# Forward pass of a graph network over 1250 nodes and 21250 edges

A Trainium2 kernel in Tile, and a series of changes to it. Each change is traced through the code, then its result is given.

The kernel turns 21250 edges into a 1250 by 1250 count matrix by matmuls of one-hot blocks in PSUM, then runs several graph layers on it, first with fp16 pairs (`split`) and, under `tc.If(again > 0)`, again in fp32. In the split path each `build(i)` is a generator that yields once for every new `S[b]`, and at each yield the host code advances `background()`, which emits the weight and feature cuts, `gate_rows` and the `project` matmuls. These generators run while the program is being built, so they decide which instructions are written and in what order. The ten `G` tiles of 520 columns are filled in the halves `GA` and `GB` by the `scalar_tensor_tensor` held in `late`, which `project` calls one tile behind its matmuls. Waits between engines and DMA queues follow from that written order of reads and writes, and slots come from tagged pools.

## The inputs

The reference program's inputs, by name, type and shape:

~~~text
x: float32 [1250, 1024]
src: int32 [21250]
dst: int32 [21250]
L0_gnn_qmask: float32 [50, 60, 2]
L0_gnn_W1: float32 [1024, 512]
L0_gnn_b1: float32 [512]
L0_gnn_gate_w: float32 [4, 1024, 1]
L0_gnn_gate_b: float32 [4, 1]
L1_gnn_W_self0: float32 [1024, 1024]
L1_gnn_W_neigh0: float32 [1024, 1024]
L1_gnn_b0: float32 [1024]
L1_gnn_W_self1: float32 [1024, 1024]
L1_gnn_W_neigh1: float32 [1024, 1024]
L1_gnn_b1: float32 [1024]
L2_gnn_W: float32 [1024, 1024]
L2_gnn_a: float32 [1, 2048]
L3_gnn_W: float32 [1024, 1024]
L3_gnn_b: float32 [1024]
~~~

## The kernel

This version passes the check below. Parts that the changes do not touch are left out, as marked.

~~~python
import math
from contextlib import ExitStack
import concourse.bass as bass
import concourse.tile as tile
from concourse import mybir
F32 = mybir.dt.float32
F16 = mybir.dt.float16
BF16 = mybir.dt.bfloat16
I32 = mybir.dt.int32
U8 = mybir.dt.uint8
AF = mybir.ActivationFunctionType
OP = mybir.AluOpType
AX = mybir.AxisListType
PSUM = bass.MemoryType.PSUM
DRAM = bass.MemoryType.DRAM
P = 128
N = 1250
D = 1024
H = 512
E = 21250
EB = 125
NB = 170
NT = 10
KD = 8
NK = 4
SZ = [min(P, N - P * i) for i in range(NT)]
OFF = [P * i for i in range(NT)]
CH = [(0, 384, 0, 3), (384, 384, 3, 6), (768, 482, 6, 10)]
FW = 209
SUB = 64
GA = (0, 260)
GB = (260, 520)
HALF = [(0, 5, 0, 640), (5, 10, 640, 610)]
EG = [(0, 4, 0, 512, 2), (4, 8, 512, 512, 2), (8, 10, 1024, 226, 4)]
HC = [(0, 342), (342, 342), (684, 341)]
EPS = 1e-5
BG0, BG1, BG2, BG3, BG4, BG5, BG6 = 20, 3, 3, 1, 8, 1000, 1
class Scales:
    def __init__(self, split):
        p = (lambda e: 2.0 ** e) if split else (lambda e: 1.0)
        self.x = p(8)
        self.w = p(10)
        self.g = p(8)
        self.m = p(8)
        self.n = p(10)
        self.h = p(7)
        self.y = p(7)
        self.h2 = p(8)
        self.e = p(9)
        self.z = p(7)
class Net:
    def __init__(self, tc, a, split):
        self.tc, self.nc, self.a, self.split = tc, tc.nc, a, split
        self.s = Scales(split)
        self.parts = (0, 1) if split else (0,)
        self.nflag = 0
    def pair(self, pool, shape, tag, name):
        if self.split:
            return pool.tile([P, 2] + shape, F16, tag=tag, name=name)
        return pool.tile([P, 1] + shape, F32, tag=tag, name=name)
    def terms(self, lf, rf):
        if not self.split:
            return [(lf(0), rf(0))]
        return [(lf(0), rf(0)), (lf(0), rf(1)), (lf(1), rf(0))]
    def product(self, ps, terms, first=True, last=True):
        n = len(terms)
        for t, (l, r) in enumerate(terms):
            self.nc.tensor.matmul(ps, l, r, start=(first and t == 0), stop=(last and t == n - 1))
    def flag(self, sz):
        if not self.split:
            return None
        c = self.nflag
        self.nflag += 1
        assert c < self.FL.shape[1]
        return self.FL[:sz, c:c + 1]
    def cut(self, dst, src, scale, sz, watch=False, act_scale=None):
        nc = self.nc
        if not self.split:
            nc.vector.tensor_scalar(dst(0), src, scale, None, op0=OP.mult)
            return
        if isinstance(scale, float):
            nc.scalar.activation(dst(0), src, AF.Copy, scale=scale)
        else:
            nc.scalar.activation(dst(0), src, AF.Identity, scale=scale)
        nc.vector.scalar_tensor_tensor(dst(1), src, scale, dst(0), op0=OP.mult, op1=OP.subtract,
                                       accum_out=self.flag(sz) if watch else None)
    def setup(self, ctx):
        nc, tc = self.nc, self.tc
        self.cp = ctx.enter_context(tc.tile_pool(name="cp", bufs=1))
        self.pp = ctx.enter_context(tc.tile_pool(name="pp", bufs=6, space=PSUM))
        self.dp = ctx.enter_context(tc.tile_pool(name="dp", bufs=1, space=DRAM))
        cp = self.cp
        self.identf = cp.tile([P, P], F32, name="identf")
        jp = cp.tile([P, P], I32, name="jp")
        nc.gpsimd.iota(jp, pattern=[[1, P]], base=0, channel_multiplier=-1)
        nc.vector.tensor_scalar(self.identf, jp, 0.0, None, op0=OP.is_equal)
        self.ident = self.identf
        if self.split:
            self.ident = cp.tile([P, P], F16, name="ident")
            nc.vector.tensor_copy(self.ident, self.identf)
        self.epsc = cp.tile([P, 1], F32, name="epsc")
        nc.vector.memset(self.epsc, EPS)
        self.gb = cp.tile([P, NK], F32, name="gb")
        nc.sync.dma_start(self.gb, bass.AP(tensor=self.a["gate_b"].tensor, offset=0, ap=[[0, P], [1, NK]]))
        self.b0 = cp.tile([P, KD], F32, name="b0")
        nc.sync.dma_start(self.b0, self.a["b0"].rearrange("(m p) -> p m", p=P))
        if self.s.h != 1.0:
            nc.vector.tensor_scalar(self.b0, self.b0, self.s.h, None, op0=OP.mult)
        self.deg = cp.tile([P, NT], F32, name="deg")
        nc.vector.memset(self.deg, 1.0)
        self.al = cp.tile([P, NT], F32, name="al")
        self.ar = cp.tile([P, NT], F32, name="ar")
        nc.vector.memset(self.al, 0.0)
        nc.vector.memset(self.ar, 0.0)
        self.vars = cp.tile([P, 3, NT], F32, name="vars")
        nc.vector.memset(self.vars, 1.0)
        if self.split:
            self.FL = cp.tile([P, 128], F32, name="FL")
            nc.vector.memset(self.FL, 0.0)
        fc = F16 if self.split else F32
        self.Cd = self.dp.tile([N, N], fc, name="Cd")
        self.CTd = self.dp.tile([N, N], fc, name="CTd")
        self.RAd = self.dp.tile([N, H], F32, name="RAd")
        self.X1d = self.dp.tile([N, D], F32, name="X1d")
        self.X2d = self.dp.tile([N, D], F32, name="X2d")
        self.X3d = self.dp.tile([N, D], F32, name="X3d")
        self.ctp = ctx.enter_context(tc.tile_pool(name="ctp", bufs=1 if self.split else 2))
        self.rowp = ctx.enter_context(tc.tile_pool(name="rowp", bufs=2))
    def ps(self, name="ps"):
        return self.pp.tile([P, 512], F32, tag="ps", name=name)
    def tp(self, shape, dt, name="tp"):
        return self.pp.tile(shape, dt, tag="tp", name=name, bufs=2)
    def row(self, cols, name):
        nc = self.nc
        t = self.rowp.tile([P, N], F32, tag="row", name=name)
        for i0 in range(0, NT, 4):
            i1 = min(NT, i0 + 4)
            ps = self.tp([P, 512], F32, "prow")
            for i in range(i0, i1):
                nc.tensor.transpose(ps[:, (i - i0) * P:(i - i0) * P + SZ[i]],
                                    cols[i].to_broadcast([SZ[i], P]), self.identf[:SZ[i], :SZ[i]])
            e = min(N, i1 * P)
            nc.vector.tensor_copy(t[:, i0 * P:e], ps[:, :e - i0 * P])
        return t
    def load_b(self, name, n, tag="row"):
        t = self.rowp.tile([P, n], F32, tag=tag, name=name)
        ap = self.a[name]
        self.nc.sync.dma_start(t, bass.AP(tensor=ap.tensor, offset=ap.offset, ap=[[0, P], [1, n]]))
        return t
    def edges(self, bp):
        nc = self.nc
        ei = bp.tile([EB, 2, NB], I32, name="ei")
        nc.sync.dma_start(ei[:, 1], self.a["dst"])
        nc.sync.dma_start(ei[:, 0], self.a["src"])
        self.ef = bp.tile([EB, 2, NB], F32, name="ef")
        nc.vector.tensor_copy(self.ef, ei)
        w = FW + 1 if self.split else NT * P
        self.iota = bp.tile([P, w], F16, name="iota")
        nc.gpsimd.iota(self.iota, pattern=[[1, w]], base=0, channel_multiplier=0,
                       allow_small_or_imprecise_dtypes=True)
    def counts_banded(self, bp):
        nc, tc = self.nc, self.tc
        self.edges(bp)
        src, dst = self.ef[:, 0], self.ef[:, 1]
        r = bp.tile([EB, NB], F32, name="er")
        v = bp.tile([EB, NB], F32, name="ev")
        g = bp.tile([EB, NB], F32, name="eg")
        nc.vector.tensor_copy(r, src)
        nc.vector.memset(v, 1.0)
        for f in range(1, 6):
            nc.vector.tensor_scalar(g, src, float(FW * f), None, op0=OP.is_ge)
            nc.vector.scalar_tensor_tensor(r, g, -float(FW), r, op0=OP.mult, op1=OP.add)
            nc.vector.scalar_tensor_tensor(v, g, 16.0 ** f - 16.0 ** (f - 1), v, op0=OP.mult, op1=OP.add)
        over = bp.tile([P, 1], F32, name="over")
        nc.vector.memset(over, -(2.0 ** 24 - 1) * 2.0 ** 20)
        self.degs = self.cp.tile([P, 2, NT], F32, name="degs")
        nc.vector.memset(self.degs, 0.5)
        bands = []
        for n0 in range(0, N, SUB):
            n1 = min(N, n0 + SUB)
            lo, hi = ((n * E / N, 4.75 * math.sqrt(2e4 * n / N * (1 - n / N))) for n in (n0, n1))
            bands.append((n0, n1, max(0, math.floor((lo[0] - lo[1]) / EB)),
                          min(NB, math.ceil((hi[0] + hi[1]) / EB))))
        width = max(hi - lo for _, _, lo, hi in bands)
        iota2 = bp.tile([EB, width, SUB], F16, name="iota2")
        nc.gpsimd.iota(iota2, pattern=[[0, width], [1, SUB]], base=0, channel_multiplier=0,
                       allow_small_or_imprecise_dtypes=True)
        self.CT = self.ctp.tile([P, NT, N], F16, tag="ct", name="CT")
        S, targets, rows = {}, {}, {}
        def prepare(u):
            if u >= len(bands):
                return
            n0, n1, lo, hi = bands[u]
            nb, w = hi - lo, n1 - n0
            dsh = bp.tile([EB, width], F32, tag="dsh", name="dsh", bufs=2)
            nc.vector.tensor_scalar(dsh[:, :nb], dst[:, lo:hi], -float(n0), None, op0=OP.add)
            drep = bp.tile([EB, width, SUB], F16, tag="drep", name="drep", bufs=2)
            nc.scalar.activation(drep[:, :nb], dsh[:, :nb, None].to_broadcast([EB, nb, SUB]), AF.Copy)
            t = bp.tile([EB, width, SUB], BF16, tag="W", name="W", bufs=3)
            nc.vector.tensor_tensor(t[:, :nb], drep[:, :nb], iota2[:, :nb], op=OP.is_equal)
            targets[u] = t
        per = P // SUB
        for u in range(per):
            prepare(u)
        def build(i):
            sz = SZ[i]
            ps = self.ps("psC")
            for u in range(per * i, min(per * (i + 1), len(bands))):
                n0, n1, lo, hi = bands[u]
                r0, r1 = n0 - OFF[i], n1 - OFF[i]
                t = targets.pop(u)
                for b in range(lo, hi):
                    if b not in S:
                        S[b] = bp.tile([EB, FW], BF16, tag="S", name="S", bufs=14)
                        nc.vector.tensor_scalar(S[b], self.iota[:EB, :FW], r[:, b:b + 1], v[:, b:b + 1],
                                                op0=OP.is_equal, op1=OP.mult)
                        yield
                    nc.tensor.matmul(ps[r0:r1, :FW], t[:, b - lo, :r1 - r0], S[b], start=(b == lo),
                                     stop=(b == hi - 1))
                prepare(u + per)
            v32 = bp.tile([P, FW], I32, name="v32", tag="v32", bufs=2)
            nib = bp.tile([P, 2, FW], I32, name="nib", tag="nib", bufs=2)
            c16 = bp.tile([P, 6 * FW], F16, name="c16", tag="c16", bufs=2)
            nc.scalar.activation(v32[:sz], ps[:sz, :FW], AF.Copy)
            nc.scalar.activation(nib[:sz, 0].bitcast(F32), ps[:sz, :FW], AF.Relu, bias=over[:sz], scale=2.0 ** 20,
                                 accum_out=self.flag(sz))
            nc.vector.tensor_scalar(nib[:sz, 0], v32[:sz], 0x0F0F0F, None, op0=OP.bitwise_and)
            nc.vector.tensor_scalar(nib[:sz, 1], v32[:sz], 4, 0x0F0F0F, op0=OP.logical_shift_right,
                                    op1=OP.bitwise_and)
            out = c16.rearrange("p (b q c) -> p q b c", b=3, q=2)
            byt = nib.bitcast(U8).rearrange("p q (c b) -> p q b c", b=4)
            for q in range(2):
                nc.scalar.activation(out[:sz, q], byt[:sz, q, :3], AF.Copy, accum_out=self.degs[:sz, q, i:i + 1])
            nc.gpsimd.dma_start(self.Cd[OFF[i]:OFF[i] + sz, :], c16[:sz, :N])
            rows[i] = c16
        def turn(i):
            sz, c16 = SZ[i], rows.pop(i)
            for j0, j1 in ((0, 8), (8, 10)):
                t = self.tp([P, 8, P], F16, "tpC")
                for j in range(j0, j1):
                    nc.tensor.transpose(t[:SZ[j], j - j0, :sz], c16[:sz, OFF[j]:OFF[j] + SZ[j]],
                                        self.ident[:sz, :sz])
                full = [j for j in range(j0, j1) if SZ[j] == P]
                nc.scalar.activation(self.CT[:, full[0]:full[-1] + 1, OFF[i]:OFF[i] + sz],
                                     t[:, :len(full), :sz], AF.Copy)
                if j1 == NT:
                    nc.scalar.activation(self.CT[:SZ[9], 9, OFF[i]:OFF[i] + sz], t[:SZ[9], 9 - j0, :sz],
                                         AF.Copy)
        return build, turn
    def counts_general(self, bp):
        nc = self.nc
        self.edges(bp)
        src, dst = self.ef[:, 0], self.ef[:, 1]
        cs = [(0, 418), (418, 416), (834, 416)]
        for i in range(NT):
            ps = [self.ps(f"psC{c}") for c in range(3)]
            for b in range(NB):
                s = bp.tile([EB, N], BF16, tag="S", name="S", bufs=3)
                w = bp.tile([EB, P], BF16, tag="W", name="W", bufs=3)
                nc.vector.tensor_scalar(s, self.iota[:EB, :N], src[:, b:b + 1], None, op0=OP.is_equal)
                nc.vector.tensor_scalar(w[:, :SZ[i]], self.iota[:EB, OFF[i]:OFF[i] + SZ[i]], dst[:, b:b + 1],
                                        None, op0=OP.is_equal)
                for c, (o, n) in enumerate(cs):
                    nc.tensor.matmul(ps[c][:SZ[i], :n], w[:, :SZ[i]], s[:, o:o + n], start=(b == 0),
                                     stop=(b == NB - 1))
            cr = bp.tile([P, N], F32, tag="cr", name="cr", bufs=2)
            for c, (o, n) in enumerate(cs):
                nc.vector.tensor_copy(cr[:SZ[i], o:o + n], ps[c][:SZ[i], :n])
            nc.vector.reduce_sum(self.deg[:SZ[i], i:i + 1], cr[:SZ[i]], axis=AX.X)
            nc.sync.dma_start(self.Cd[OFF[i]:OFF[i] + SZ[i], :], cr[:SZ[i]])
            for j in range(NT):
                t = self.tp([P, P], F32, "tpC")
                nc.tensor.transpose(t[:SZ[j], :SZ[i]], cr[:SZ[i], OFF[j]:OFF[j] + SZ[j]],
                                    self.identf[:SZ[i], :SZ[i]])
                ct = bp.tile([P, P], F32, tag="ctt", name="ctt", bufs=3)
                nc.vector.tensor_copy(ct[:SZ[j], :SZ[i]], t[:SZ[j], :SZ[i]])
                nc.sync.dma_start(self.CTd[OFF[j]:OFF[j] + SZ[j], OFF[i]:OFF[i] + SZ[i]], ct[:SZ[j], :SZ[i]])
    def ct(self, j):
        if self.split:
            return self.CT[:SZ[j], j]
        t = self.ctp.tile([P, N], F32, tag="ct", name="ctj")
        self.nc.sync.dma_start(t[:SZ[j]], self.CTd[OFF[j]:OFF[j] + SZ[j], :])
        return t[:SZ[j]]
    def ct3(self, j):
        t = self.ct(j)
        if not self.split:
            self.nc.vector.tensor_add(t[:, OFF[j]:OFF[j] + SZ[j]], t[:, OFF[j]:OFF[j] + SZ[j]],
                                      self.identf[:SZ[j], :SZ[j]])
        return t
    def c(self, d):
        if self.split:
            return self.C[:SZ[d], d]
        t = self.ctp.tile([P, N], F32, tag="ct", name="cd")
        self.nc.sync.dma_start(t[:SZ[d]], self.Cd[OFF[d]:OFF[d] + SZ[d], :])
        return t[:SZ[d]]
    def load_counts(self, d, name, plus=False):
        nc = self.nc
        t = self.ctp.tile([P, NT, N], F16, tag="ct", name=name)
        for j in range(NT):
            nc.sync.dma_start(t[:SZ[j], j], d[OFF[j]:OFF[j] + SZ[j], :])
        if plus:
            for j in range(NT):
                nc.vector.tensor_add(t[:SZ[j], j, OFF[j]:OFF[j] + SZ[j]], t[:SZ[j], j, OFF[j]:OFF[j] + SZ[j]],
                                     self.ident[:SZ[j], :SZ[j]])
        return t
    def refine(self, y, d, pool, name):
        nc = self.nc
        t = pool.tile(list(y.shape), F32, name=name, tag=name)
        nc.vector.tensor_mul(t, y, y)
        nc.vector.tensor_mul(t, t, d)
        nc.vector.tensor_scalar(t, t, -0.5, 1.5, op0=OP.mult, op1=OP.add)
        nc.vector.tensor_mul(y, y, t)
    def degrees(self):
        nc, cp, s = self.nc, self.cp, self.s
        if self.split:
            nc.vector.tensor_add(self.deg, self.degs[:, 0], self.degs[:, 1])
        d1 = cp.tile([P, NT], F32, name="d1")
        nc.vector.tensor_scalar(d1, self.deg, 1.0, None, op0=OP.max)
        self.dinv1 = cp.tile([P, NT], F32, name="dinv1")
        nc.vector.reciprocal(self.dinv1, d1)
        dis = cp.tile([P, NT], F32, name="dis")
        nc.scalar.activation(dis, self.dinv1, AF.Sqrt)
        self.refine(dis, d1, cp, "nr")
        d3 = cp.tile([P, NT], F32, name="d3")
        nc.vector.tensor_scalar(d3, self.deg, 1.0, None, op0=OP.add)
        i3 = cp.tile([P, NT], F32, name="i3")
        nc.vector.reciprocal(i3, d3)
        self.dinv3 = cp.tile([P, NT], F32, name="dinv3")
        nc.scalar.activation(self.dinv3, i3, AF.Sqrt)
        self.refine(self.dinv3, d3, cp, "nr")
        def scaled(x, f, name):
            t = cp.tile([P, NT], F32, name=name)
            nc.vector.tensor_scalar(t, x, f, None, op0=OP.mult)
            return t
        self.disg = scaled(dis, s.g, "disg")
        self.diso = scaled(dis, 1.0 / (s.g * s.m), "diso")
        self.dinvy = scaled(self.dinv1, 1.0 / s.y, "dinvy")
        self.d3n = scaled(self.dinv3, s.n, "d3n")
        self.d3z = scaled(self.dinv3, s.z / s.n, "d3z")
    def norm(self, r, sz, pool, stat=None):
        nc = self.nc
        st = pool.tile([P, 2, 6], F32, tag="st", name="st", bufs=2)
        for c in range(2):
            nc.vector.bn_stats(st[:sz, c], r[:sz, c * 512:(c + 1) * 512])
        mean, y = self.moments(st, sz, pool, stat)
        nc.vector.tensor_scalar(r[:sz], r[:sz], mean, y, op0=OP.subtract, op1=OP.mult)
    def moments(self, st, sz, pool, stat):
        nc = self.nc
        mv = pool.tile([P, 2], F32, tag="mv", name="mv", bufs=2)
# ... lines 350 to 352 left out
        q = pool.tile([P, 4], F32, tag="q", name="q", bufs=2)
# ... lines 354 to 360 left out
        return mv[:sz, 0:1], y
    def transposed(self, src, i, dst):
        nc, sz = self.nc, SZ[i]
        nb = 8 if self.split else 4
        for p in self.parts:
            for m0 in range(0, KD, nb):
                t = self.tp([P, nb, P], F16 if self.split else F32, "tpX")
                for m in range(nb):
                    nc.tensor.transpose(t[:, m, :sz], src[:sz, p, (m0 + m) * P:(m0 + m + 1) * P],
                                        self.ident[:sz, :sz])
                nc.vector.tensor_copy(dst(p, m0, m0 + nb), t[:, :, :sz])
    def weight_rows(self, name, k, pool, tag, watch=True):
        nc = self.nc
        st = self.rp.tile([P, D], F32, tag="r", name="wst")
        nc.sync.dma_start(st, self.a[name][k * P:(k + 1) * P, :])
        w = self.pair(pool, [D], tag, f"w_{name}")
        self.cut(lambda p: w[:, p], st, self.s.w, P, watch=watch)
        return w
    def weight_cols(self, name, m, pool, tag):
        nc = self.nc
        st = self.rp.tile([P, KD, P], F32, tag="r", name="wst")
        nc.sync.dma_start(st, self.a[name][:, m * P:(m + 1) * P].rearrange("(k p) n -> p k n", p=P))
        w = self.pair(pool, [KD, P], tag, f"w_{name}")
        self.cut(lambda p: w[:, p].rearrange("p k n -> p (k n)"), st.rearrange("p k n -> p (k n)"), self.s.w, P,
                 watch=True)
        return w
    def layer0(self, ctx):
# ... lines 388 to 390 left out
        cb = left.enter_context(tc.tile_pool(name="cb", bufs=1))
        gp = right.enter_context(tc.tile_pool(name="gp", bufs=NT, side="right"))
        mp = [right.enter_context(tc.tile_pool(name="mp0", bufs=NT, side="right"))]
        if self.split:
            build, turn = self.counts_banded(cb)
        else:
            self.counts_general(cb)
        bp_ctx = ExitStack()
        bp = bp_ctx.enter_context(tc.tile_pool(name="bp", bufs=1, side="right"))
        self.staged = 0
        def stage(shape, name):
            self.staged += 1
            if self.staged % 7 < 4:
                return bp.tile(shape, F32, name=name, tag="st", bufs=4)
            return mp[0].tile(shape, F32, name=name, tag="mt", bufs=3)
        xT = {(h, k): self.pair(bp, [640], f"xT{h}{k}", "xTp") for h in range(2) for k in range(KD)}
        W1U = self.pair(bp, [KD, 8 + H], "W1U", "W1U")
        V = bp.tile([P, 4, 8], F32, name="V")
        bS = bp.tile([P, 8 + H], F32, name="bS")
        b1c = bp.tile([P, 4], F32, name="b1c")
        us = bp.tile([P, 72], F32, name="us")
        nc.scalar.dma_start(V, a["V"].rearrange("(t p) v -> p t v", p=P))
        nc.scalar.dma_start(bS[:, 8:], bass.AP(tensor=a["b1h"].tensor, offset=0, ap=[[0, P], [1, H]]))
        nc.scalar.dma_start(b1c, a["b1h"].rearrange("(t p) -> p t", p=P))
        def load_w1(k):
            ws = stage([P, H], "w1")
            nc.sync.dma_start(ws, a["W1"][k * P:(k + 1) * P, :])
            return lambda: self.cut(lambda p: W1U[:, p, k, 8:], ws, s.w, P)
        def load_x(h, k):
            _, _, c0, w = HALF[h]
            st = stage([P, 640], "xs")
            nc.sync.dma_start(st[:, :w], a["xT"][k * P:(k + 1) * P, c0:c0 + w])
            return lambda: self.cut(lambda p: xT[h, k][:, p, :w], st[:, :w], s.x, P)
        def loads():
            todo = [(load_w1, (k,)) for k in range(KD)] + [(load_x, (h, k)) for h in range(2) for k in range(KD)]
            ready = []
            for f, args in todo:
                if len(ready) == 7:
                    yield ready.pop(0)
                ready.append(f(*args))
            yield from ready
        w1t = {}
        for c in range(2):
            for t in range(4):
                w1t[c, t] = mp[0].tile([P, 512], F32, name="w1t", tag="M0")
                nc.sync.dma_start(w1t[c, t], a["W1T"][t * P:(t + 1) * P, c * 512:(c + 1) * 512])
        def gate_rows():
            ut = [mp[0].tile([8, 512], F32, name="ut", tag="mt", bufs=3) for c in range(2)]
            ub = mp[0].tile([8, 1], F32, name="ub", tag="qb", bufs=2 * NT)
            for c in range(2):
                ps = self.ps("put")
                for t in range(4):
                    nc.tensor.matmul(ps[:8], V[:, t], w1t[c, t], start=(t == 0), stop=(t == 3))
                nc.scalar.activation(ut[c], ps[:8], AF.Copy)
            ps = self.ps("pub")
            for t in range(4):
                nc.tensor.matmul(ps[:8, :1], V[:, t], b1c[:, t:t + 1], start=(t == 0), stop=(t == 3))
            nc.scalar.activation(ub, ps[:8, :1], AF.Copy)
            pu = self.ps("pu")
            for k in range(KD):
                nc.tensor.transpose(pu[:, k * 8:k * 8 + 8], ut[k // 4][:, (k % 4) * P:(k % 4 + 1) * P],
                                    self.identf[:8, :8])
            nc.tensor.transpose(pu[:, 64:72], ub.to_broadcast([8, P]), self.identf[:8, :8])
            nc.vector.tensor_copy(us, pu[:, :72])
            nc.vector.tensor_copy(bS[:, :8], us[:, 64:72])
            if self.split:
                self.cut(lambda p: W1U[:, p, :, :8], us[:, :64].rearrange("p (k v) -> p k v", v=8), s.w, P)
            else:
                nc.vector.tensor_copy(W1U[:, 0, :, :8], us[:, :64].rearrange("p (k v) -> p k v", v=8))
        G = [gp.tile([P, 8 + H], F32, tag="G", name="G") for _ in range(NT)]
        Gp = {}
        def project(c0, c1, tiles):
            late = None
            for i in tiles:
                ps = self.ps("psx")
                sz, o = SZ[i], ps[:SZ[i], :c1 - c0]
                h = i // 5
                q = OFF[i] - HALF[h][2]
                for k in range(KD):
                    self.product(o, self.terms(lambda p: xT[h, k][:, p, q:q + sz], lambda p: W1U[:, p, k, c0:c1]),
                                 k == 0, k == KD - 1)
                    if k == 2 and late:
                        late()
                    yield
                late = lambda i=i, sz=sz, o=o: nc.vector.scalar_tensor_tensor(
                    G[i][:sz, c0:c1], o, 1.0 / (s.x * s.w), bS[:sz, c0:c1], op0=OP.mult, op1=OP.add)
            late()
        def split_g(part):
            c0, c1 = (GA, GB)[part]
            for i in range(NT):
                t = self.pair(self.gp2 if part else gp, [c1 - c0], f"Gp{part}", f"Gp{part}")
                self.cut(lambda p: t[:SZ[i], p], G[i][:SZ[i], c0:c1], self.disg[:SZ[i], i:i + 1], SZ[i])
                Gp[part, i] = t
        def gates(k):
            row = self.row([G[i][:SZ[i], k:k + 1] for i in range(NT)], "prow")
            qb = []
            for j in range(NT):
                q = mp[0].tile([P, 1], F32, tag="qb", name="qb", bufs=2 * NT)
                nc.vector.tensor_add(q[:SZ[j]], G[j][:SZ[j], 4 + k:5 + k], self.gb[:SZ[j], k:k + 1])
                qb.append(q)
            return row, qb
        def matrix(k, h, row, qb):
            _, _, c0, w = HALF[h]
            out = []
            for j in range(NT):
                sz = SZ[j]
                t = mp[0].tile([P, 640], F32, tag="mt", name="mt", bufs=3)
                nc.scalar.activation(t[:sz, :w], row[:sz, c0:c0 + w], AF.Tanh, bias=qb[j][:sz])
                m = self.pair(mp[h], [640], f"M{h}", f"M{h}")
                if self.split:
                    nc.vector.scalar_tensor_tensor(t[:sz, :w], t[:sz, :w], s.m, self.ct(j)[:, c0:c0 + w],
                                                   op0=OP.mult, op1=OP.mult)
                    nc.scalar.activation(m[:sz, 0, :w], t[:sz, :w], AF.Copy)
                    nc.vector.tensor_sub(m[:sz, 1, :w], t[:sz, :w], m[:sz, 0, :w])
                else:
                    nc.vector.tensor_mul(m[:sz, 0, :w], t[:sz, :w], self.ct(j)[:, c0:c0 + w])
                out.append(m)
            return out
        ld = loads()
        first = next(ld)
        if not self.split:
            for i in range(NT):
                nc.gpsimd.dma_start(self.RAd[OFF[i]:OFF[i] + SZ[i], :], a["x"][OFF[i]:OFF[i] + SZ[i], :H])
            gate_rows()
            first()
            for f in ld:
                f()
        else:
            def cuts(n):
                for _ in range(n):
                    f = next(ld, None)
                    if f:
                        f()
                    yield
            def copies():
                for i in range(NT):
                    nc.gpsimd.dma_start(self.RAd[OFF[i]:OFF[i] + SZ[i], :], a["x"][OFF[i]:OFF[i] + SZ[i], :H])
            def background():
                for _ in range(BG0):
                    yield
                first()
                for _ in cuts(7):
                    for _ in range(BG1):
                        yield
                gate_rows()
                for _ in cuts(8):
                    for _ in range(BG2):
                        yield
                pr = project(*GA, range(NT))
                for u, _ in enumerate(pr):
                    if u < 8 * BG3:
                        next(x1)
                    yield
                yield from project(*GB, range(NT))
            x1 = cuts(100)
            bg = background()
            n = 0
            for i in range(NT):
                for u, _ in enumerate(build(i)):
                    if i and u == BG4:
                        turn(i - 1)
                    n += 1
                    for _ in range(1 if n < BG5 else BG6):
                        next(bg, None)
            copies()
            turn(NT - 1)
            for j in range(NT):
                nc.gpsimd.dma_start(self.CTd[OFF[j]:OFF[j] + SZ[j], :], self.CT[:SZ[j], j])
        if not self.split:
            for _ in project(*GA, range(NT)):
                pass
        self.degrees()
        row, qb = gates(0)
        M = [None, None]
# ... lines 565 to 567 left out
        for _ in bg if self.split else project(*GB, range(NT)):
            pass
        for i in range(NT):
            nc.gpsimd.dma_start(self.RAd[OFF[i]:OFF[i] + SZ[i], :], G[i][:SZ[i], 8:], accum_op=OP.add)
        bp_ctx.close()
        left.close()
        self.rp = ctx.enter_context(tc.tile_pool(name="rp", bufs=4))
        self.hlp = ctx.enter_context(tc.tile_pool(name="hlp", bufs=2))
        self.s1 = ctx.enter_context(tc.tile_pool(name="s1", bufs=NT))
        mp.append(right.enter_context(tc.tile_pool(name="mp1", bufs=NT, side="right", reuse_waits="tile")))
        self.gp2 = right.enter_context(tc.tile_pool(name="gp2", bufs=NT, side="right"))
        if not self.split:
            M[0] = matrix(0, 0, row, qb)
        M[1] = matrix(0, 1, row, qb)
# ... lines 582 to 584 left out
        st0 = self.cp.tile([P, NT, 3, 6], F32, name="st0")
        for k in range(NK):
            last = k == NK - 1
            if k == 1:
                for i in range(NT):
                    r = self.rp.tile([P, H], F32, tag="r", name="ra")
                    nc.sync.dma_start(r[:SZ[i]], self.RAd[OFF[i]:OFF[i] + SZ[i], :])
                    nc.vector.bn_stats(st0[:SZ[i], i, 0], r[:SZ[i]])
            if last:
                for i in range(NT):
                    r = self.rp.tile([P, H], F32, tag="r", name="xh")
# ... lines 596 to 637 left out
    def close0(self, i, G, st, b1r):
        nc, s, sz = self.nc, self.s, SZ[i]
        rows = slice(OFF[i], OFF[i] + sz)
        r = self.rp.tile([P, D], F32, tag="r", name="r0")
# ... lines 642 to 650 left out
    def slot(self, shape, name):
        return self.pair(self.s1, shape, "s1", name)
    def layer1a(self, X1):
        nc, tc, s = self.nc, self.tc, self.s
        with tc.tile_pool(name="big", bufs=1, side="right") as big:
            XT = self.pair(big, [KD, N], "XT", "XT")
            ZT = self.pair(big, [KD, N], "ZT", "ZT")
# ... lines 658 to 661 left out
            for m in range(KD):
                ws = self.weight_cols("Ws0", m, self.s4, "s4")
                wn = self.weight_cols("Wn0", m, self.s4, "s4")
                for o, w, i0, i1 in CH:
# ... lines 666 to 669 left out
                    t = self.tmp.tile([P, 512], F32, tag="tmp", name="th")
# ... lines 671 to 678 left out
    def gather_t(self, X, ct, row, dst, kind):
        nc = self.nc
        ms = [(0, 1)] + [(m,) for m in range(2, KD)]
        for grp in ms:
# ... lines 683 to 690 left out
            for m in grp:
                for c, (o, w, i0, i1) in enumerate(CH):
                    t = self.tmp.tile([P, 512], F32, tag="tmp", name="tz")
# ... lines 694 to 703 left out
    def layer1b(self, hT):
# ... lines 705 to 707 left out
        Y = []
# ... lines 709 to 717 left out
        UA = self.attention_rows()
        Ws = [self.weight_rows("Ws1", k, s5, "s5") for k in range(KD)]
        XT = []
        pend = None
        for i in range(NT):
            sz = SZ[i]
            rows = slice(OFF[i], OFF[i] + sz)
            r = self.rp.tile([P, D], F32, tag="r", name="r1")
# ... lines 726 to 747 left out
            for u, dst in ((0, self.al), (1, self.ar)):
                junk = self.tmp.tile([P, D], BF16, tag="tmp", name="junk")
# ... lines 750 to 755 left out
    def attention_rows(self):
        nc = self.nc
        a2 = [self.rowp.tile([P, D], F32, tag="row", name=f"a2{u}") for u in range(2)]
        for u in range(2):
            nc.sync.dma_start(a2[u], bass.AP(tensor=self.a["a2"].tensor, offset=u * D, ap=[[0, P], [1, D]]))
        cols = self.cp.tile([P, 2, KD], F32, name="uac")
        for k in range(KD):
            st = self.rp.tile([P, D], F32, tag="r", name="w2st")
            nc.sync.dma_start(st, self.a["W2"][k * P:(k + 1) * P, :])
            for u in range(2):
                junk = self.tmp.tile([P, D], BF16, tag="tmp", name="junk")
                nc.vector.scalar_tensor_tensor(junk, st, 1.0, a2[u], op0=OP.mult, op1=OP.mult,
                                               accum_out=cols[:, u, k:k + 1])
        UA = []
        for u in range(2):
            t = self.rowp.tile([P, D], F32, tag="row", name=f"ua{u}")
# ... lines 772 to 779 left out
    def layer2(self, XT):
        nc, tc, s = self.nc, self.tc, self.s
        s5 = self.s5
        W = [self.weight_rows("W2", k, *((self.s4, "s4") if k < 4 else (s5, "s5"))) for k in range(KD)]
# ... lines 784 to 786 left out
        nar = self.cp.tile([P, 2, NT], F32, name="nar")
        nc.vector.tensor_scalar(nar[:, 0], self.ar, -1.0, None, op0=OP.mult)
        nc.vector.tensor_scalar(nar[:, 1], self.ar, -0.1, None, op0=OP.mult)
        ET = {}
        def weights(g):
            _, _, c0, w, per = EG[g]
            for d in range(NT):
                sz = SZ[d]
                if d % per == 0:
                    t = (s5.tile([P, per, 2, w], F16, tag="s5", name="ET") if self.split else
                         s5.tile([P, per, 1, w], F32, tag="s5", name="ET"))
                ET[g, d] = t[:, d % per]
                e = [self.tmp.tile([P, 512], F32, tag="tmp", name=f"te{u}") for u in range(2)]
# ... lines 800 to 814 left out
        HH = []
# ... lines 816 to 833 left out
        for i in range(NT):
# ... lines 835 to 839 left out
            r = self.rp.tile([P, D], F32, tag="r", name="r2")
            nc.sync.dma_start(r[:sz], self.X2d[rows, :])
            rinv = self.cp.tile([P, 1], F32, tag="rinv", name="rinv", bufs=2)
            for c in (2, 0, 1):
# ... lines 844 to 851 left out
                t = [self.tmp.tile([P, 512], F32, tag="tmp", name=f"tl{u}") for u in range(2)]
# ... lines 853 to 865 left out
    def layer3(self, X3, W3):
# ... lines 867 to 869 left out
        ZT = [self.slot([KD, P], "ZT3") for _ in range(NT)]
        self.gather_t(X3, self.ct3, dr,
                      lambda m, c: (lambda p, b0, b1: ZT[b0 // P][:, p, m, :b1 - b0]), 2)
        for i in range(NT):
            sz = SZ[i]
            rows = slice(OFF[i], OFF[i] + sz)
            r = self.rp.tile([P, D], F32, tag="r", name="r3")
            nc.sync.dma_start(r[:sz], self.X3d[rows, :])
            for c in range(2):
# ... lines 879 to 882 left out
                t = self.tmp.tile([P, 512], F32, tag="tmp", name="to")
# ... lines 884 to 888 left out
    def verdict(self, keep):
        nc, cp = self.nc, self.cp
        nf = self.FL.shape[1]
        K = nf + 3 * NT + 3 * NT
        ck = cp.tile([P, K], F32, name="ck")
# ... lines 894 to 907 left out
        two = cp.tile([P, 2], F32, name="two")
        nc.vector.reduce_sum(two[:, 0:1], ck, axis=AX.X)
        nc.vector.reduce_sum(two[:, 1:2], self.deg, axis=AX.X)
        ones = cp.tile([P, 1], F32, name="ones")
# ... lines 912 to 914 left out
        v = cp.tile([1, 2], F32, name="v2")
# ... lines 916 to 920 left out
    def run(self, keep=None):
        tc = self.tc
        with ExitStack() as ctx:
            self.setup(ctx)
            X1 = self.layer0(ctx)
            self.tmp = ctx.enter_context(tc.tile_pool(name="tmp", bufs=4))
            self.s4 = ctx.enter_context(tc.tile_pool(name="s4", bufs=4))
            hT = self.layer1a(X1)
            self.s5 = ctx.enter_context(tc.tile_pool(name="s5", bufs=20, side="right"))
            XT = self.layer1b(hT)
# ... lines 931 to 934 left out
_IN = ["xT", "x", "src", "dst", "W1", "W1T", "V", "b1h", "gate_b", "Ws0", "Wn0", "b0", "Ws1", "Wn1", "b1", "W2",
       "a2", "W3", "b3"]
def program(tc, a):
    nc = tc.nc
    with tc.tile_pool(name="kp", bufs=1) as kp:
        keep = kp.tile([1, 1], I32, name="keep")
        Net(tc, a, True).run(keep)
        again = nc.values_load(keep[0:1, 0:1], min_val=0, max_val=1)
    with tc.If(again > 0):
        Net(tc, a, False).run()
def kernel(x, src, dst, L0_gnn_qmask, L0_gnn_W1, L0_gnn_b1, L0_gnn_gate_w, L0_gnn_gate_b, L1_gnn_W_self0,
# ... lines 946 to 963 left out
    a = {k: nc.dram_tensor(k, v.shape, mybir.dt.from_np(v.dtype), kind="ExternalInput").ap()
         for k, v in arrays.items()}
    a["out"] = nc.dram_tensor("out", (N, D), F32, kind="ExternalOutput").ap()
# ... lines 967 to 971 left out
~~~

## The check

Each version is built for the chip and then run in the instruction-level simulator with its race detector on. The run must end, and the outputs must be finite and agree with the reference within bounds. A version can fail by a data race (a PSUM bank conflict among them), a semaphore race, a deadlock, NaN or inf, wrong values, a read of memory that it has not written, or a refusal by the build. The simulator fills memory that was never written with NaN and refuses most reads of bytes that still belong to an earlier tile. Tile gives a tile its slot at its first write; tiles of one tag take their slots in the order in which the code first writes them, while other ready work may be reordered; a deadlock over slots is found when the kernel is built.

## Change 1, to the kernel above

~~~diff
--- before.py
+++ after.py
@@ -34,7 +34,7 @@
 EG = [(0, 4, 0, 512, 2), (4, 8, 512, 512, 2), (8, 10, 1024, 226, 4)]
 HC = [(0, 342), (342, 342), (684, 341)]
 EPS = 1e-5
-BG0, BG1, BG2, BG3, BG4, BG5, BG6 = 20, 3, 3, 1, 8, 1000, 1
+BG0, BG1, BG2, BG3, BG4, BG5, BG6 = 4, 3, 3, 4, 8, 1000, 1
 class Scales:
     def __init__(self, split):
         p = (lambda e: 2.0 ** e) if split else (lambda e: 1.0)
@@ -101,9 +101,9 @@
         self.epsc = cp.tile([P, 1], F32, name="epsc")
         nc.vector.memset(self.epsc, EPS)
         self.gb = cp.tile([P, NK], F32, name="gb")
-        nc.sync.dma_start(self.gb, bass.AP(tensor=self.a["gate_b"].tensor, offset=0, ap=[[0, P], [1, NK]]))
+        nc.scalar.dma_start(self.gb, bass.AP(tensor=self.a["gate_b"].tensor, offset=0, ap=[[0, P], [1, NK]]))
         self.b0 = cp.tile([P, KD], F32, name="b0")
-        nc.sync.dma_start(self.b0, self.a["b0"].rearrange("(m p) -> p m", p=P))
+        nc.scalar.dma_start(self.b0, self.a["b0"].rearrange("(m p) -> p m", p=P))
         if self.s.h != 1.0:
             nc.vector.tensor_scalar(self.b0, self.b0, self.s.h, None, op0=OP.mult)
         self.deg = cp.tile([P, NT], F32, name="deg")
@@ -164,13 +164,12 @@
         src, dst = self.ef[:, 0], self.ef[:, 1]
         r = bp.tile([EB, NB], F32, name="er")
         v = bp.tile([EB, NB], F32, name="ev")
-        g = bp.tile([EB, NB], F32, name="eg")
-        nc.vector.tensor_copy(r, src)
-        nc.vector.memset(v, 1.0)
-        for f in range(1, 6):
-            nc.vector.tensor_scalar(g, src, float(FW * f), None, op0=OP.is_ge)
-            nc.vector.scalar_tensor_tensor(r, g, -float(FW), r, op0=OP.mult, op1=OP.add)
-            nc.vector.scalar_tensor_tensor(v, g, 16.0 ** f - 16.0 ** (f - 1), v, op0=OP.mult, op1=OP.add)
+        q = bp.tile([EB, NB], F32, name="eq")
+        mid, big = (FW - 1) // 2, 1.5 * 2.0 ** 23
+        nc.vector.tensor_scalar(q, src, -float(mid), 1.0 / FW, op0=OP.add, op1=OP.mult)
+        nc.vector.tensor_scalar(q, q, big, big, op0=OP.add, op1=OP.subtract)
+        nc.vector.scalar_tensor_tensor(r, q, -float(FW), src, op0=OP.mult, op1=OP.add)
+        nc.vector.tensor_scalar(v.bitcast(I32), q, 2.0 ** 25, 127 * 2.0 ** 23, op0=OP.mult, op1=OP.add)
         over = bp.tile([P, 1], F32, name="over")
         nc.vector.memset(over, -(2.0 ** 24 - 1) * 2.0 ** 20)
         self.degs = self.cp.tile([P, 2, NT], F32, name="degs")
@@ -424,16 +423,19 @@
         def loads():
             todo = [(load_w1, (k,)) for k in range(KD)] + [(load_x, (h, k)) for h in range(2) for k in range(KD)]
             ready = []
-            for f, args in todo:
+            for n, (f, args) in enumerate(todo):
+                if n == 2 * KD:
+                    load_w1t()
                 if len(ready) == 7:
                     yield ready.pop(0)
                 ready.append(f(*args))
             yield from ready
         w1t = {}
-        for c in range(2):
-            for t in range(4):
-                w1t[c, t] = mp[0].tile([P, 512], F32, name="w1t", tag="M0")
-                nc.sync.dma_start(w1t[c, t], a["W1T"][t * P:(t + 1) * P, c * 512:(c + 1) * 512])
+        def load_w1t():
+            for c in range(2):
+                for t in range(4):
+                    w1t[c, t] = mp[0].tile([P, 512], F32, name="w1t", tag="M0")
+                    nc.sync.dma_start(w1t[c, t], a["W1T"][t * P:(t + 1) * P, c * 512:(c + 1) * 512])
         def gate_rows():
             ut = [mp[0].tile([8, 512], F32, name="ut", tag="mt", bufs=3) for c in range(2)]
             ub = mp[0].tile([8, 1], F32, name="ub", tag="qb", bufs=2 * NT)
@@ -441,11 +443,13 @@
                 ps = self.ps("put")
                 for t in range(4):
                     nc.tensor.matmul(ps[:8], V[:, t], w1t[c, t], start=(t == 0), stop=(t == 3))
+                    yield
                 nc.scalar.activation(ut[c], ps[:8], AF.Copy)
             ps = self.ps("pub")
             for t in range(4):
                 nc.tensor.matmul(ps[:8, :1], V[:, t], b1c[:, t:t + 1], start=(t == 0), stop=(t == 3))
             nc.scalar.activation(ub, ps[:8, :1], AF.Copy)
+            yield
             pu = self.ps("pu")
             for k in range(KD):
                 nc.tensor.transpose(pu[:, k * 8:k * 8 + 8], ut[k // 4][:, (k % 4) * P:(k % 4 + 1) * P],
@@ -511,10 +515,11 @@
         if not self.split:
             for i in range(NT):
                 nc.gpsimd.dma_start(self.RAd[OFF[i]:OFF[i] + SZ[i], :], a["x"][OFF[i]:OFF[i] + SZ[i], :H])
-            gate_rows()
             first()
             for f in ld:
                 f()
+            for _ in gate_rows():
+                pass
         else:
             def cuts(n):
                 for _ in range(n):
@@ -532,17 +537,21 @@
                 for _ in cuts(7):
                     for _ in range(BG1):
                         yield
-                gate_rows()
                 for _ in cuts(8):
                     for _ in range(BG2):
                         yield
-                pr = project(*GA, range(NT))
-                for u, _ in enumerate(pr):
-                    if u < 8 * BG3:
-                        next(x1)
+                more = cuts(8)
+                for u, _ in enumerate(project(*GB, range(5))):
+                    if u % BG3 == 0:
+                        next(more, None)
                     yield
-                yield from project(*GB, range(NT))
-            x1 = cuts(100)
+                for _ in gate_rows():
+                    next(more, None)
+                    yield
+                yield from project(*GA, range(NT))
+                half.append(1)
+                yield from project(*GB, range(5, NT))
+            half = []
             bg = background()
             n = 0
             for i in range(NT):
@@ -552,6 +561,8 @@
                     n += 1
                     for _ in range(1 if n < BG5 else BG6):
                         next(bg, None)
+            while not half:
+                next(bg)
             copies()
             turn(NT - 1)
             for j in range(NT):
~~~

The change computes the band index `q`, and from it `r` and `v`, by rounding and exponent bits, defers the `w1t` loads, makes `gate_rows` a generator and reorders `background`. Two things are to be checked: whether `r` and `v` equal the remainder and 16 to the band for every `src`, and whether `xT`, `W1U`, `w1t` and `G` are each written before `project`, `gate_rows` and `gates(0)` read them.

For `src` = 209f + c, with c from 0 to 208, `q` first holds f + (c - 104)/209, at most 104/209 from f. Near `big`, 1.5 * 2^23, fp32 values lie 1 apart, and the Trainium skill's VectorE page gives fp32 as the internal precision, so adding and subtracting `big` leaves exactly f. Hence `r` is c. The bits of `v` are (127 + 4f) * 2^23, exact in fp32 and below 2^31 for f up to 5: the float 16^f.

`first()` and `cuts(7)` fill `W1U` columns 8 onward and `cuts(8)` fills `xT[0, k]`; the tenth `next` on `ld` issues `load_w1t()`. Of `W1U` and `xT`, `project(*GB, range(5))` reads only these. Its 40 steps call `next(more, None)` ten times, so `xT[1, k]` is complete before `gate_rows`, which writes `W1U` columns 0 to 7 before `GA` is projected.

`GA` ends with yield 4 + 21 + 24 + 40 + 9 + 80 = 178, while `build` gives 170 steps, one per block. `while not half` adds nine; the ninth runs the last `late()` before `gates(0)`. The unsplit path exhausts every generator in order.

Verdict: it passes the check.

Result: the version passed the check.

## Change 2, on top of change 1

~~~diff
--- before.py
+++ after.py
@@ -34,7 +34,7 @@
 EG = [(0, 4, 0, 512, 2), (4, 8, 512, 512, 2), (8, 10, 1024, 226, 4)]
 HC = [(0, 342), (342, 342), (684, 341)]
 EPS = 1e-5
-BG0, BG1, BG2, BG3, BG4, BG5, BG6 = 4, 3, 3, 4, 8, 1000, 1
+BG0, BG1, BG2, BG3, BG4, BG5, BG6 = 20, 3, 3, 1, 8, 1000, 1
 class Scales:
     def __init__(self, split):
         p = (lambda e: 2.0 ** e) if split else (lambda e: 1.0)
@@ -101,9 +101,9 @@
         self.epsc = cp.tile([P, 1], F32, name="epsc")
         nc.vector.memset(self.epsc, EPS)
         self.gb = cp.tile([P, NK], F32, name="gb")
-        nc.scalar.dma_start(self.gb, bass.AP(tensor=self.a["gate_b"].tensor, offset=0, ap=[[0, P], [1, NK]]))
+        nc.sync.dma_start(self.gb, bass.AP(tensor=self.a["gate_b"].tensor, offset=0, ap=[[0, P], [1, NK]]))
         self.b0 = cp.tile([P, KD], F32, name="b0")
-        nc.scalar.dma_start(self.b0, self.a["b0"].rearrange("(m p) -> p m", p=P))
+        nc.sync.dma_start(self.b0, self.a["b0"].rearrange("(m p) -> p m", p=P))
         if self.s.h != 1.0:
             nc.vector.tensor_scalar(self.b0, self.b0, self.s.h, None, op0=OP.mult)
         self.deg = cp.tile([P, NT], F32, name="deg")
~~~

The change sets `BG0` back to 20 and `BG3` to 1, and issues the `gb` and `b0` loads from the sync queue instead of the scalar queue. Two things are to be checked: whether all `GA` columns of `G` are written before `gates(0)` under the new step counts, and whether `more` has made every cut of `xT` and released its staging slots before `gate_rows` and `project` need them.

`build` yields once per new `S[b]`, and the bands cover blocks 0 to 169, so its loop advances `bg` 170 times. The yields of `bg` now end at 20 for `BG0`, 41 for `cuts(7)`, 65 for `cuts(8)`, 105 for `project(*GB, range(5))`, 114 for `gate_rows` and 194 for `project(*GA, range(NT))`. Step 170 therefore lies inside `GA`. `while not half` then takes 25 more; the last resumes `GA` past its final yield, runs `late()`, appends to `half` and stops at the first yield of `project(*GB, range(5, NT))`. All `GA` columns are written before `gates(0)`.

With `BG3` at 1, `u % BG3` is always 0, so the first eight `GB` steps, yields 66 to 73, make the eight cuts of `xT[1, k]`. Tile 5, their first reader, starts at yield 155. All 24 staging tiles, nine of them under `mt`, have their cuts written before `gate_rows` first writes `ut`, so its two `mt` slots come free.

Moving `gb` and `b0` to the sync queue leaves their readers waiting on the same DMA completion.

Verdict: it passes the check.

Result: the version passed the check.

## Change 3, to the kernel above

~~~diff
--- before.py
+++ after.py
@@ -557,16 +557,15 @@
             for j in range(NT):
                 nc.gpsimd.dma_start(self.CTd[OFF[j]:OFF[j] + SZ[j], :], self.CT[:SZ[j], j])
         if not self.split:
-            for _ in project(*GA, range(NT)):
-                pass
+            project(*GA, range(NT))
         self.degrees()
         row, qb = gates(0)
         M = [None, None]
         if self.split:
             M[0] = matrix(0, 0, row, qb)
         split_g(0)
-        for _ in bg if self.split else project(*GB, range(NT)):
-            pass
+        if not self.split:
+            project(*GB, range(NT))
         for i in range(NT):
             nc.gpsimd.dma_start(self.RAd[OFF[i]:OFF[i] + SZ[i], :], G[i][:SZ[i], 8:], accum_op=OP.add)
         bp_ctx.close()
~~~

The change replaces the loops over `project` in the unsplit path with bare calls, and drops the loop over `bg` that followed `split_g(0)` in the split path. Two things are to be checked: whether every step of `bg` has run before the `RAd` accumulation reads `G`, and whether the bare `project` calls issue the matmuls and writes that fill `G` in the unsplit path.

`build` yields once per new `S[b]`; the bands cover blocks 0 to 169, so `bg` is advanced 170 times. Its yields are 20 for `BG0`, 21 for `cuts(7)`, 24 for `cuts(8)` and 80 for `GA`, 145 together. The other 25 fall in `project(*GB, range(NT))`: eight each for tiles 0, 1 and 2, and one for tile 3. `late()` for a tile runs at `k == 2` of the next, so only `G[0]` and `G[1]` have columns 260 to 519; `G[2]` waits for a step of tile 3 that is not taken.

No printed line before the accumulation advances `bg` again. `gates(0)` and `split_g(0)` read only columns below 260, which are written. The `RAd` loop then reads `G[i][:SZ[i], 8:]`, and at i = 2 columns 260 to 519 of that range were never written.

The bare `project` calls are a second fault: each only makes a generator and emits no matmul. They lie under `if not self.split`, which `program` reaches after the split path, so `G[2]` is met first.

Verdict: it reads memory that it has not written, or goes out of bounds.

Result: the version read memory that it had not written, or went out of bounds.

~~~text
RuntimeError: Attempt to read data for sbuf tensor G_202 (id: 65) accessed memory that's partially uninitialized
~~~

## Change 4, to the kernel above

~~~diff
--- before.py
+++ after.py
@@ -34,7 +34,6 @@
 EG = [(0, 4, 0, 512, 2), (4, 8, 512, 512, 2), (8, 10, 1024, 226, 4)]
 HC = [(0, 342), (342, 342), (684, 341)]
 EPS = 1e-5
-BG0, BG1, BG2, BG3, BG4, BG5, BG6 = 20, 3, 3, 1, 8, 1000, 1
 class Scales:
     def __init__(self, split):
         p = (lambda e: 2.0 ** e) if split else (lambda e: 1.0)
@@ -186,7 +185,7 @@
         nc.gpsimd.iota(iota2, pattern=[[0, width], [1, SUB]], base=0, channel_multiplier=0,
                        allow_small_or_imprecise_dtypes=True)
         self.CT = self.ctp.tile([P, NT, N], F16, tag="ct", name="CT")
-        S, targets, rows = {}, {}, {}
+        S, targets = {}, {}
         def prepare(u):
             if u >= len(bands):
                 return
@@ -214,7 +213,6 @@
                         S[b] = bp.tile([EB, FW], BF16, tag="S", name="S", bufs=14)
                         nc.vector.tensor_scalar(S[b], self.iota[:EB, :FW], r[:, b:b + 1], v[:, b:b + 1],
                                                 op0=OP.is_equal, op1=OP.mult)
-                        yield
                     nc.tensor.matmul(ps[r0:r1, :FW], t[:, b - lo, :r1 - r0], S[b], start=(b == lo),
                                      stop=(b == hi - 1))
                 prepare(u + per)
@@ -232,9 +230,6 @@
             for q in range(2):
                 nc.scalar.activation(out[:sz, q], byt[:sz, q, :3], AF.Copy, accum_out=self.degs[:sz, q, i:i + 1])
             nc.gpsimd.dma_start(self.Cd[OFF[i]:OFF[i] + sz, :], c16[:sz, :N])
-            rows[i] = c16
-        def turn(i):
-            sz, c16 = SZ[i], rows.pop(i)
             for j0, j1 in ((0, 8), (8, 10)):
                 t = self.tp([P, 8, P], F16, "tpC")
                 for j in range(j0, j1):
@@ -246,7 +241,7 @@
                 if j1 == NT:
                     nc.scalar.activation(self.CT[:SZ[9], 9, OFF[i]:OFF[i] + sz], t[:SZ[9], 9 - j0, :sz],
                                          AF.Copy)
-        return build, turn
+        return build
     def counts_general(self, bp):
         nc = self.nc
         self.edges(bp)
@@ -392,7 +387,7 @@
         gp = right.enter_context(tc.tile_pool(name="gp", bufs=NT, side="right"))
         mp = [right.enter_context(tc.tile_pool(name="mp0", bufs=NT, side="right"))]
         if self.split:
-            build, turn = self.counts_banded(cb)
+            build = self.counts_banded(cb)
         else:
             self.counts_general(cb)
         bp_ctx = ExitStack()
@@ -409,6 +404,8 @@
         bS = bp.tile([P, 8 + H], F32, name="bS")
         b1c = bp.tile([P, 4], F32, name="b1c")
         us = bp.tile([P, 72], F32, name="us")
+        for i in range(NT):
+            nc.gpsimd.dma_start(self.RAd[OFF[i]:OFF[i] + SZ[i], :], a["x"][OFF[i]:OFF[i] + SZ[i], :H])
         nc.scalar.dma_start(V, a["V"].rearrange("(t p) v -> p t v", p=P))
         nc.scalar.dma_start(bS[:, 8:], bass.AP(tensor=a["b1h"].tensor, offset=0, ap=[[0, P], [1, H]]))
         nc.scalar.dma_start(b1c, a["b1h"].rearrange("(t p) -> p t", p=P))
@@ -460,7 +457,6 @@
         G = [gp.tile([P, 8 + H], F32, tag="G", name="G") for _ in range(NT)]
         Gp = {}
         def project(c0, c1, tiles):
-            late = None
             for i in tiles:
                 ps = self.ps("psx")
                 sz, o = SZ[i], ps[:SZ[i], :c1 - c0]
@@ -516,57 +512,33 @@
             for f in ld:
                 f()
         else:
-            def cuts(n):
-                for _ in range(n):
-                    f = next(ld, None)
-                    if f:
-                        f()
-                    yield
-            def copies():
-                for i in range(NT):
-                    nc.gpsimd.dma_start(self.RAd[OFF[i]:OFF[i] + SZ[i], :], a["x"][OFF[i]:OFF[i] + SZ[i], :H])
-            def background():
-                for _ in range(BG0):
-                    yield
-                first()
-                for _ in cuts(7):
-                    for _ in range(BG1):
-                        yield
-                gate_rows()
-                for _ in cuts(8):
-                    for _ in range(BG2):
-                        yield
-                pr = project(*GA, range(NT))
-                for u, _ in enumerate(pr):
-                    if u < 8 * BG3:
-                        next(x1)
-                    yield
-                yield from project(*GB, range(NT))
-            x1 = cuts(100)
-            bg = background()
-            n = 0
+            order = [(GA, t) for t in range(NT)] + [(GB, t) for t in range(NT)]
             for i in range(NT):
-                for u, _ in enumerate(build(i)):
-                    if i and u == BG4:
-                        turn(i - 1)
-                    n += 1
-                    for _ in range(1 if n < BG5 else BG6):
-                        next(bg, None)
-            copies()
-            turn(NT - 1)
+                build(i)
+                if i == 1:
+                    first()
+                if 1 <= i <= 4:
+                    for q in range(6):
+                        f = next(ld, None)
+                        if f:
+                            f()
+                if i == 2:
+                    gate_rows()
+                if i >= 4:
+                    for part, t in order[4 * (i - 4):4 * (i - 3)]:
+                        project(*part, (t,))
             for j in range(NT):
                 nc.gpsimd.dma_start(self.CTd[OFF[j]:OFF[j] + SZ[j], :], self.CT[:SZ[j], j])
         if not self.split:
-            for _ in project(*GA, range(NT)):
-                pass
+            project(*GA, range(NT))
         self.degrees()
         row, qb = gates(0)
         M = [None, None]
         if self.split:
             M[0] = matrix(0, 0, row, qb)
         split_g(0)
-        for _ in bg if self.split else project(*GB, range(NT)):
-            pass
+        if not self.split:
+            project(*GB, range(NT))
         for i in range(NT):
             nc.gpsimd.dma_start(self.RAd[OFF[i]:OFF[i] + SZ[i], :], G[i][:SZ[i], 8:], accum_op=OP.add)
         bp_ctx.close()
~~~

The change replaces the generator interleaving with a fixed schedule of `build`, cuts, `gate_rows` and `project` calls, merges `turn` into `build`, and moves the `RAd` copies earlier. Two things are to be checked: whether each `project` call, given its remaining `yield` and `late`, writes its columns of `G` before `gates(0)`, and whether all cuts into `W1U` and `xT` precede the `project` calls that read them.

`project` still holds `yield` in its `k` loop, so calling it only creates a generator object. The new schedule writes `project(*part, (t,))` as a statement for all 20 entries of `order`, and nothing iterates the results. No matmul into `psx` is emitted and no `scalar_tensor_tensor` writes `G`. `gates(0)` adds `G[j][:SZ[j], 4 + k:5 + k]` to `self.gb`, and its first `nc.vector.tensor_add` reads column 4 of `G[0]`, a tile with no write before it.

The cuts are in order. `build` has lost its only `yield` and runs as a plain function. At i = 1 `first()` and six cuts run, followed by six `next` calls at each of i = 2, 3 and 4, 24 calls in all for the 23 cuts after `first()`. `gate_rows()` runs at i = 2, and the first `project` call stands after the cuts of i = 4.

The dropped `late = None` is a second fault: `late` is local and would be unbound when tested at `k == 2`. The body never starts, so the unwritten read in `gates(0)` comes first.

Verdict: it reads memory that it has not written, or goes out of bounds.

Result: the version read memory that it had not written, or went out of bounds.

~~~text
RuntimeError: Attempt to read data for sbuf tensor G_210 (id: 63) accessed memory that's uninitialized
~~~

## Change 5, on top of change 1

~~~diff
--- before.py
+++ after.py
@@ -549,9 +549,7 @@
                     next(more, None)
                     yield
                 yield from project(*GA, range(NT))
-                half.append(1)
                 yield from project(*GB, range(5, NT))
-            half = []
             bg = background()
             n = 0
             for i in range(NT):
@@ -561,8 +559,6 @@
                     n += 1
                     for _ in range(1 if n < BG5 else BG6):
                         next(bg, None)
-            while not half:
-                next(bg)
             copies()
             turn(NT - 1)
             for j in range(NT):
~~~

The change removes the `half` marker and the `while not half` loop that advanced `bg` between the `build` loop and `copies()`. Two things are to be checked: whether the steps of `bg` taken inside the `build` loop complete `project(*GA, range(NT))`, so that `gates(0)` and `split_g(0)` read written columns of `G`, and whether the later loop over `bg` writes all remaining columns before the `RAd` accumulation.

The `build` loop advances `bg` once per new `S[b]`, and the bands cover blocks 0 to 169: 170 steps. Before `GA`, `bg` yields 4 times for `BG0`, 21 for `cuts(7)`, 24 for `cuts(8)`, 40 for `project(*GB, range(5))` and 9 for `gate_rows`, 98 in all. That leaves 72 of the 80 steps of `project(*GA, range(NT))`, which is nine tiles of eight. Step 170 stops at the last `k` of tile 8. Its `late()` is called only at `k == 2` of tile 9, and tile 9 has not begun.

`GB` has covered tiles 0 to 4 only, so `G[8]` and `G[9]` have no write at all. `gates(0)` reads column 4 of all ten tiles with `nc.vector.tensor_add`, and the one on `G[8]` reads unwritten memory.

The later `for _ in bg` does exhaust `bg`, so every column is written before the `RAd` accumulation. Those writes stand after `gates(0)` and `split_g(0)` in the code; the earlier reads do not wait for them, and the gate row would take unwritten bytes.

Verdict: it reads memory that it has not written, or goes out of bounds.

Result: the version read memory that it had not written, or went out of bounds.

~~~text
RuntimeError: Attempt to read data for sbuf tensor G_179 (id: 63) accessed memory that's uninitialized
~~~
